# A change to a kernel

A Trainium2 kernel in raw Bass. Each change is traced through the code before it is run; then its result is given, and at the end why.

## The inputs

From the reference program:

~~~python
kernel_name = 'mk_macaron_d1_jaxref_r8_4f4652'
~~~

The reference program's inputs, by name, type and shape:

~~~text
L0_attn_x: float32 [4, 256, 256]
L0_attn_Wr: float32 [256, 256]
L0_attn_Wk: float32 [256, 256]
L0_attn_Wv: float32 [256, 256]
L0_attn_Wg: float32 [256, 256]
L0_attn_Wo: float32 [256, 256]
L0_attn_time_decay: float32 [16, 16]
L0_attn_time_first: float32 [16, 16]
L0_attn_tm_k: float32 [256]
L0_attn_tm_v: float32 [256]
L0_attn_tm_r: float32 [256]
L0_attn_tm_g: float32 [256]
L0_attn_ln_w: float32 [256]
L0_attn_ln_b: float32 [256]
L0_ffn_gate_weight: float32 [16, 256]
L0_ffn_e_score_correction_bias: float32 [16]
L0_ffn_gate_proj: float32 [16, 176, 256]
L0_ffn_up_proj: float32 [16, 176, 256]
L0_ffn_down_proj: float32 [16, 256, 176]
L0_ffn_shared_gate_w: float32 [352, 256]
L0_ffn_shared_up_w: float32 [352, 256]
L0_ffn_shared_down_w: float32 [256, 352]
~~~

## The kernel

This version passes the check below. Parts that the changes do not touch are left out, as marked.

~~~python
from contextlib import ExitStack
import concourse.bass as bass
import numpy as np
from concourse import mybir
F32 = mybir.dt.float32
F32R = mybir.dt.float32r
ALU = mybir.AluOpType
ACT = mybir.ActivationFunctionType
AX_X = mybir.AxisListType.X
P = 128
BATCH, SEQ, C = 4, 256, 256
TOKENS = BATCH * SEQ
HALVES = 2
N = TOKENS // HALVES
HB = BATCH // HALVES
K = C // P
HEADS, D = 16, 16
E, I, GROUPS, TOP_GROUPS, TOP_K, N_SHARED = 16, 176, 4, 2, 6, 2
ROUTE_SCALE = 2.5
EPS = 1e-5
SHARED_TILES = -(-I * N_SHARED // P)
EXPERT_TILES = E * I // P
TILES = SHARED_TILES + EXPERT_TILES
PASSES = 2 * HALVES
STEPS = PASSES * TILES
WCOLS = 2 * K * P + C
TT = N // P
UNITS = K * D
RAW, GR, DR = 3, 3, 6
BR, IR = 3, 4
CR = 3
PR, VR, SR = 3, 4, 3
DOWN_LAG = 3
GU = 2 * K * P
C_HEAD, C_IDENT, C_GATE = 0, P, 2 * P
C_BIAS = C_GATE + K * E
C_RSTE = C_BIAS + E
C_RSTG = C_RSTE + TT * E
C_PAR = C_RSTG + TT * GROUPS
PARAMS = ("time_decay", "time_first", "tm_v", "tm_k", "tm_r", "tm_g", "ln_w", "ln_b")
C_END = C_PAR + K * len(PARAMS)
MIX = ("v", "k", "r", "g")
AT_SPLIT, AT_NORM_B, AT_DECAY = 5, 10, 14
AT_NORM_A, AT_MIX, AT_UNITS, AT_PREP = 2, 3, 6, 7
SLOTS_PER_STEP, SCAN_LAG, READ_LAG, SUM_LAG = 3, 1, 2, 4
SLOTS = UNITS + SUM_LAG
V_AHEAD, CB_AHEAD = 4, 3
AT_OUT = AT_UNITS + -(-SLOTS // SLOTS_PER_STEP)
AT_HALF_OUT = AT_UNITS + (D - 1 + SUM_LAG) // SLOTS_PER_STEP + 1
AT_NORM_O, AT_NORM_F = AT_OUT + 1, AT_OUT + 3
assert AT_NORM_F + 3 < TILES
EARLY, MIDDLE, LATE = range(3)
def norm_places():
    places = {"f1": ((AT_NORM_B, LATE), (AT_NORM_B + 1, LATE))}
    for a in range(HALVES):
        at = TILES * (a + 1)
        places[f"a{a}"] = ((at + AT_NORM_A, EARLY), (at + AT_NORM_A, LATE))
        places[f"o{a}"] = ((at + AT_NORM_O, MIDDLE), (at + AT_NORM_O + 1, EARLY))
        places[f"f{a + 2}"] = ((at + AT_NORM_F, LATE), (at + AT_NORM_F + 1, LATE))
    return places
PLACES = norm_places()
ROUTE_AT = (-1, AT_NORM_B + 2, TILES + AT_NORM_F + 2, 2 * TILES + AT_NORM_F + 2)
def downs_at(s):
    p, t = divmod(s, TILES)
    if p and t == DOWN_LAG - 2:
        return (s - DOWN_LAG, s - DOWN_LAG + 1)
    if s < DOWN_LAG or p and t == DOWN_LAG - 1:
        return ()
    return (s - DOWN_LAG,)
def means_at(s, *where):
    return [n for n in PLACES if PLACES[n][0][0] == s and PLACES[n][0][1] in where]
def variances_at(s, *where):
    return [n for n in PLACES if PLACES[n][1][0] == s and PLACES[n][1][1] in where]
def routed_at(s):
    return ROUTE_AT.index(s) if s in ROUTE_AT else None
NORM = {"f0": 0, "f1": 1, "a0": 2, "o0": 3, "f2": 4, "a1": 5, "o1": 6, "f3": 7}
def macaron(nc, x_d, w_d, aw_d, c_d, sums_d, comb_d, out_d):
    ctx = ExitStack()
    with ctx:
        def sb(name, shape, dt=F32):
            return ctx.enter_context(nc.sbuf_tensor(name, shape, dt))
        def pb(name, shape):
            return ctx.enter_context(nc.psum_tensor(name, shape, F32))
        def sem(name):
            return ctx.enter_context(nc.semaphore(name))
        cst = sb("cst", [P, C_END])
        ones_c = sb("ones_c", [P, P])
        sum_j = sb("sum_j", [P, D, P])
        head_ones = cst[:, C_HEAD:C_HEAD + P]
        ident = cst[:, C_IDENT:C_IDENT + P]
        gate_t = cst[:, C_GATE:C_GATE + K * E].rearrange("p (k e) -> p k e", k=K)
        bias = cst[:, C_BIAS:C_BIAS + E]
        def par(name, k):
            at = C_PAR + K * PARAMS.index(name) + k
            return cst[:, at:at + 1]
        eps = sb("eps", [P, 1])
        lam = sb("lam", [P, K])
        decay = sb("decay", [P, K])
        decay_t = sb("decay_t", [P, K, N])
        early = sb("early", [P, (2 + PR) * N])
        assert (2 + PR) * N == 5 * K * C
        aw_raw = early[:].rearrange("p (m k c) -> p m k c", m=5, k=K)
        aw_hi = sb("aw_hi", [P, 5, K, C], F32R)
        aw_lo = sb("aw_lo", [P, 5, K, C], F32R)
        x = sb("x", [P, K, TOKENS])
        w_raw = sb("w_raw", [P, RAW, WCOLS])
        w_hi = sb("w_hi", [P, GR, GU], F32R)
        w_lo = sb("w_lo", [P, GR, GU], F32R)
        d_hi = sb("d_hi", [P, DR, C], F32R)
        d_lo = sb("d_lo", [P, DR, C], F32R)
        h_hi = sb("h_hi", [P, 2, K, N], F32R)
        h_lo = sb("h_lo", [P, 2, K, N], F32R)
        sil = sb("sil", [P, BR, N])
        inter = sb("inter", [P, BR, N])
        in_hi = sb("in_hi", [P, IR, N], F32R)
        in_lo = sb("in_lo", [P, IR, N], F32R)
        cb = sb("cb", [P, CR, N])
        var_t = sb("var_t", [P, N // 32, 32])
        sd = sb("sd", [P, N // 32])
        rsd = sb("rsd", [P, N // 32])
        rstd = sb("rstd", [P, N])
        score = sb("score", [P, TT, E])
        choice = sb("choice", [P, TT, E])
        pair = sb("pair", [P, 2, TT * GROUPS, 2])
        g4 = sb("g4", [P, 8, TT, GROUPS])
        g1 = sb("g1", [P, 8, TT])
        rt = sb("rt", [P, 5, TT, E])
        top8 = sb("top8", [P, TT, 8])
        comb = sb("comb", [P, TT, E])
        comb_t = sb("comb_t", [E, N])
        ha = sb("ha", [P, K, N])
        hf = ha
        xx = sb("xx", [P, K, N])
        xm = sb("xm", [P, 2, K, N])
        xc, sq = xm[:, 0], xm[:, 1]
        xm_hi = sb("xm_hi", [P, 2, K, N], F32R)
        xm_lo = sb("xm_lo", [P, 2, K, N], F32R)
# ... lines 138 to 144 left out
        Y = pb("Y", [P, K, N])
        G = [pb("G0", [P, N]), pb("G1", [P, N])]
        U = [pb("U0", [P, N]), pb("U1", [P, N])]
        A = [pb("A0", [P, N]), pb("A1", [P, N])]
        O = A[1]
# ... lines 150 to 181 left out
        def half_x(half):
            return x[:, :, half * N:(half + 1) * N]
        cb_count = {x: ((x % TILES - SHARED_TILES + 1) * P - 1) // I - (x % TILES - SHARED_TILES) * P // I + 1
                    for x in range(STEPS) if x % TILES >= SHARED_TILES}
        def cb_value(s):
            slot = experts_before(s) % CR
            return 16 * sum(c for x, c in cb_count.items() if x <= s and experts_before(x) % CR == slot)
        def over_k(ap):
            return ap.unsqueeze(1).broadcast_to([P, K, N])
        def experts_before(s):
            return s // TILES * EXPERT_TILES + max(0, s % TILES - SHARED_TILES)
        def is_expert(s):
            return s % TILES >= SHARED_TILES
        def slots_of(p, t):
            if p not in (1, 2) or not AT_UNITS <= t < AT_OUT:
                return ()
            first = (t - AT_UNITS) * SLOTS_PER_STEP
            return tuple(n for n in range(first, first + SLOTS_PER_STEP) if n < SLOTS)
        @block.sync
        def _(sp):
            sp.dma_start(half_x(0), x_d[:, :, 0:N]).then_inc(x_loaded[0], 16)
            def load_vb(a, n):
                i = UNITS * a + n
                if n >= UNITS:
                    return
                k, j = divmod(n, D)
                if i >= VR:
                    sp.wait_ge(kv_done, i - VR + 1)
                rows = proj["v"][j::D, k, :]
                sp.dma_start(vb[:, i % VR, :], rows.unsqueeze(1).broadcast_to([P // D, D, N])).then_inc(
                    vb_loaded[i % VR], 16)
            def pieces(s):
                first = (s % TILES - SHARED_TILES) * P
                at = first
                while at < first + P:
                    e = at // I
                    end = min((e + 1) * I, first + P)
                    yield e, at - first, end - first
                    at = end
            def load_cb(s):
                p, t = divmod(s, TILES)
                if s < 0 or not is_expert(s):
                    return
                if t == SHARED_TILES:
# ... lines 226 to 239 left out
            for s in range(STEPS + V_AHEAD):
                load_cb(s - CB_AHEAD)
                vp, vt = divmod(s - V_AHEAD, TILES)
                if vp in (1, 2) and vt == AT_UNITS:
                    sp.wait_ge(proj_out, K * (len(MIX) * (vp - 1) + 1))
                    for n in range(VR - 1):
# ... lines 246 to 266 left out
        def _(pool):
# ... lines 268 to 274 left out
            def split_w(s):
                pool.wait_ge(w_loaded[s % RAW], 16 * (s // RAW + 1))
                pool.wait_ge(w_hi_done, s + 1)
                if s >= GR:
                    pool.wait_ge(u_done, s - GR + 1)
                nc.gpsimd.tensor_tensor(w_lo[:, s % GR, :], w_raw[:, s % RAW, 0:GU],
                                        w_hi[:, s % GR, :].bitcast(F32), ALU.subtract).then_inc(w_lo_done, 1)
            def scale(s):
                n = experts_before(s)
                pool.wait_ge(sil_done, s + 1)
                pool.wait_ge(cb_loaded[n % CR], cb_value(s))
                nc.gpsimd.tensor_tensor(sil[:, s % BR, :], sil[:, s % BR, :], cb[:, n % CR, :],
                                        ALU.mult).then_inc(scaled_done, 1)
            def slot(a, n):
                n -= READ_LAG
                i = UNITS * a + n
                if 0 <= n < UNITS:
                    pool.wait_ge(r_masked, a + 1)
                    pool.wait_ge(scan_done, i + 1)
                    if i >= PR:
                        pool.wait_ge(red_done, i - PR + 1)
                    nc.gpsimd.tensor_tensor(rs[:, i % PR, :], proj["r"][:, n // D, :], state[:, i % SR, 0:N],
                                            ALU.mult).then_inc(rs_done, 1)
            def og_low(a, k):
                pool.wait_ge(og_hi_done, K * a + k + 1)
                nc.gpsimd.tensor_tensor(og_lo[:, k, :], og[:, k, :], og_hi[:, k, :].bitcast(F32),
                                        ALU.subtract).then_inc(og_lo_done, 1)
            split_w(0)
            split_w(1)
            for s in range(STEPS):
# ... lines 305 to 314 left out
                if p in (1, 2):
                    if t == AT_HALF_OUT:
                        og_low(a, 0)
                    if t == AT_OUT - 1:
                        og_low(a, 1)
        @block.scalar
        def _(act):
            act.dma_start(cst[:], c_d).then_inc(c_loaded, 16)
            def set_decay():
                act.wait_ge(c_loaded, 16)
                nc.scalar.activation(lam[:], cst[:, C_PAR:C_PAR + K], ACT.Exp).then_inc(lam_done, 1)
                act.wait_ge(lam_done, 1)
                nc.scalar.activation(decay[:], lam[:], ACT.Exp, scale=-1.0).then_inc(decay_done, 1)
            def norm_squares(n):
                for k in range(K):
                    act.wait_ge(ln_xc, K * n + k + 1)
                    nc.scalar.activation(sq[:, k, :], xc[:, k, :], ACT.Square).then_inc(ln_sq, 1)
            def norm_root(n):
                act.wait_ge(ln_turned, n + 1)
                if n:
                    act.wait_ge(ln_rsd, n)
                else:
                    act.wait_ge(eps_set, 1)
                nc.scalar.activation(sd[:], var_t[:, :, 0], ACT.Sqrt, bias=eps[:, 0:1]).then_inc(ln_sd, 1)
            def h_high(p):
                act.wait_ge(ln_h, NORM[f"f{p}"] + 1)
                if p >= 2:
                    act.wait_ge(u_done, (p - 1) * TILES)
                nc.scalar.copy(h_hi[:, p % 2], hf[:]).then_inc(h_hi_done, 1)
            def route(p):
                act.wait_ge(logits_done, p + 1)
                if p:
                    act.wait_ge(comb_done, p)
                nc.scalar.activation(score[:], A[0][:, 0:TT * E].rearrange("p (t e) -> p t e", t=TT),
                                     ACT.Tanh, scale=0.5).then_inc(tanh_done, 1)
            def route_out(p):
                act.wait_ge(comb_tr, p + 1)
                if p:
                    act.wait_ge(comb_stored, 16 * p)
                nc.scalar.copy(comb_t[:], A[1][0:E, :]).then_inc(comb_t_done, 1)
            def w_high(s):
                act.wait_ge(w_loaded[s % RAW], 16 * (s // RAW + 1))
                if s >= GR:
                    act.wait_ge(u_done, s - GR + 1)
                nc.scalar.copy(w_hi[:, s % GR, :], w_raw[:, s % RAW, 0:GU]).then_inc(w_hi_done, 1)
            def down_high(s):
                act.wait_ge(w_loaded[s % RAW], 16 * (s // RAW + 1))
                if s >= DR:
                    act.wait_ge(down_done, K * (s - DR + 1))
                nc.scalar.copy(d_hi[:, s % DR, :], w_raw[:, s % RAW, GU:WCOLS]).then_inc(d_hi_done, 1)
            def tile(s):
                act.wait_ge(g_done, s + 1)
                if s >= BR:
                    act.wait_ge(up_done, s - BR + 1)
                nc.scalar.activation(sil[:, s % BR, :], G[s % 2][:], ACT.Silu).then_inc(sil_done, 1)
            def tile_high(s):
                act.wait_ge(up_done, s + 1)
                if s >= IR:
                    act.wait_ge(down_done, K * (s - IR + 1))
                nc.scalar.copy(in_hi[:, s % IR, :], inter[:, s % BR, :]).then_inc(in_hi_done, 1)
            def mix_high(a, m):
                i = len(MIX) * a + m
                act.wait_ge(xm_done, 2 * (i + 1))
                if i >= 2:
                    act.wait_ge(proj_mm, K * (i - 1))
                if m < 2 and a:
                    act.wait_ge(wo_mm, K * a)
                nc.scalar.copy(xm_hi[:, m % 2], xm[:, m % 2]).then_inc(xm_hi_done, 1)
            def project_out(a, m):
                for k in range(K):
                    i = K * (len(MIX) * a + m) + k
                    act.wait_ge(proj_mm, i + 1)
                    if a:
                        act.wait_ge(o_gated, K)
                    func = ACT.Tanh if MIX[m] == "g" else ACT.Copy
                    nc.scalar.activation(proj[MIX[m]][:, k, :], A[k][:], func,
                                         scale=0.5 if MIX[m] == "g" else 1.0).then_inc(proj_out, 1)
            def og_high(a, k):
                act.wait_ge(o_gated, K * a + k + 1)
                nc.scalar.copy(og_hi[:, k, :], og[:, k, :]).then_inc(og_hi_done, 1)
            def y_copy(a):
                for k in range(K):
                    act.wait_ge(wo_mm, K * a + k + 1)
                    if a:
                        act.wait_ge(ln_xc, K * (NORM["o0"] + 1))
                    nc.scalar.copy(ysb[:, k, :], A[k][:]).then_inc(y_out, 1)
            set_decay()
            norm_squares(0)
            for s in range(2):
                w_high(s)
                down_high(s)
            norm_root(0)
            h_high(0)
            route(0)
            for s in range(STEPS):
                p, t = divmod(s, TILES)
                a = p - 1
                tile(s)
                if s:
                    tile_high(s - 1)
                for n in means_at(s, EARLY):
                    norm_squares(NORM[n])
                if s + 2 < STEPS:
                    w_high(s + 2)
                    down_high(s + 2)
                if p in (1, 2) and t in (AT_MIX + 2, AT_MIX + 3):
                    project_out(a, 2 * (t - AT_MIX - 2))
                if p in (1, 2) and t == AT_MIX + 2:
                    mix_high(a, 2)
                if p in (1, 2) and t == AT_MIX:
                    mix_high(a, 0)
                    mix_high(a, 1)
                if (q := routed_at(s - 3)) is not None:
                    route_out(q)
                for n in means_at(s, MIDDLE, LATE):
                    norm_squares(NORM[n])
                for n in variances_at(s, EARLY, LATE):
                    norm_root(NORM[n])
                    if n[0] == "f":
                        h_high(int(n[1]))
                if (q := routed_at(s)) is not None:
                    route(q)
                if p == 0:
                    if 0 <= t - AT_SPLIT < 5:
                        act.wait_ge(aw_loaded, 16)
                        nc.scalar.copy(aw_hi[:, t - AT_SPLIT], aw_raw[:, t - AT_SPLIT]).then_inc(aw_hi_done, 1)
                if p in (1, 2):
                    if t in (AT_MIX + 2, AT_MIX + 3):
                        project_out(a, 2 * (t - AT_MIX - 2) + 1)
                    if t == AT_MIX + 2:
                        mix_high(a, 3)
                    if t == AT_HALF_OUT:
                        og_high(a, 0)
                    if t == AT_OUT - 1:
                        og_high(a, 1)
                    if t == AT_OUT:
                        y_copy(a)
            tile_high(STEPS - 1)
        @block.vector
        def _(dve):
            steps = [0]
            def step(ins):
                steps[0] += 1
                ins.then_inc(route_step, 1)
            def so_far():
                dve.wait_ge(route_step, steps[0])
            def norm_source(name):
                kind, i = name[0], int(name[1])
                if kind == "o":
                    dve.wait_ge(y_out, K * (i + 1))
                    return ysb
                if kind == "a":
                    dve.wait_ge(ffn_added, K * (i + 1))
                elif i < 2:
                    dve.wait_ge(x_loaded[i], 16)
                else:
                    dve.wait_ge(att_added, K * (i - 1))
                return half_x(i % HALVES)
            def norm_sum(name):
                n, src = NORM[name], norm_source(name)
                if n:
                    dve.wait_ge(ln_var, n)
                nc.vector.tensor_tensor(sq[:, 0, :], src[:, 0, :], src[:, 1, :], ALU.add).then_inc(ln_sum, 1)
            def norm_center(name):
                n, src = NORM[name], norm_source(name)
                dve.wait_ge(ln_mean, n + 1)
                if n:
                    dve.wait_ge(ln_sq, K * n)
                    dve.wait_ge(ln_h, n)
                for k in range(K):
                    nc.vector.tensor_tensor(xc[:, k, :], src[:, k, :], A[0][:],
                                            ALU.subtract).then_inc(ln_xc, 1)
            def norm_square_sum(name):
                n = NORM[name]
                dve.wait_ge(ln_sq, K * (n + 1))
                nc.vector.tensor_tensor(sq[:, 0, :], sq[:, 0, :], sq[:, 1, :], ALU.add).then_inc(ln_sqsum, 1)
            def norm_turn(name):
                n = NORM[name]
                dve.wait_ge(ln_var, n + 1)
                if n:
                    dve.wait_ge(ln_sd, n)
                nc.vector.transpose(var_t[:].rearrange("p a b -> p (a b)"), A[1][:]).then_inc(ln_turned, 1)
            def norm_scale(name, dst):
                n = NORM[name]
                dve.wait_ge(ln_sd, n + 1)
                if n:
                    dve.wait_ge(ln_rstd, n)
                nc.vector.reciprocal(rsd[:], sd[:]).then_inc(ln_rsd, 1)
                dve.wait_ge(ln_rsd, n + 1)
                if n:
                    dve.wait_ge(ln_h, n)
                nc.vector.transpose(rstd[:].rearrange("p (a b) -> p a b", b=32),
                                    rsd[:].unsqueeze(2).broadcast_to([P, N // 32, 32])).then_inc(ln_rstd, 1)
                dve.wait_ge(ln_rstd, n + 1)
                dve.wait_ge(ln_xc, K * (n + 1))
                nc.vector.tensor_tensor(dst, xc, over_k(rstd[:]), ALU.mult).then_inc(ln_h, 1)
            def ffn_scale(p):
                if p:
                    dve.wait_ge(logits_done, p)
                    dve.wait_ge(h_hi_done, p)
                    dve.wait_ge(h_lo_done, p)
                norm_scale(f"f{p}", hf[:])
            def ffn_low(p):
                dve.wait_ge(h_hi_done, p + 1)
                if p >= 2:
                    dve.wait_ge(u_done, (p - 1) * TILES)
                nc.vector.tensor_tensor(h_lo[:, p % 2], hf[:], h_hi[:, p % 2].bitcast(F32),
                                        ALU.subtract).then_inc(h_lo_done, 1)
# ... lines 523 to 541 left out
            def choose_groups(p):
                dve.wait_ge(tanh_done, p + 1)
                if p:
                    dve.wait_ge(comb_done, p)
                step(nc.vector.tensor_scalar(score[:], score[:], 0.5, 0.5, ALU.mult, ALU.add))
                so_far()
                step(nc.vector.tensor_tensor(choice[:], score[:], bias.unsqueeze(1).broadcast_to([P, TT, E]),
                                             ALU.add))
                so_far()
                by_two = choice[:].rearrange("p t (g a b) -> p (t g) a b", g=GROUPS, b=2)
                step(nc.vector.tensor_tensor(pair[:, 0], by_two[:, :, :, 0], by_two[:, :, :, 1], ALU.max))
                step(nc.vector.tensor_tensor(pair[:, 1], by_two[:, :, :, 0], by_two[:, :, :, 1], ALU.min))
                so_far()
                flat4 = [g4[:, i].rearrange("p t g -> p (t g)") for i in range(8)]
                step(nc.vector.tensor_tensor(flat4[0], pair[:, 0, :, 0], pair[:, 0, :, 1], ALU.max))
                step(nc.vector.tensor_tensor(flat4[1], pair[:, 0, :, 0], pair[:, 0, :, 1], ALU.min))
                step(nc.vector.tensor_tensor(flat4[2], pair[:, 1, :, 0], pair[:, 1, :, 1], ALU.max))
                so_far()
                step(nc.vector.tensor_tensor(flat4[7], flat4[1], flat4[2], ALU.max))
                so_far()
                step(nc.vector.tensor_tensor(flat4[3], flat4[0], flat4[7], ALU.add))
                so_far()
                gs = g4[:, 3]
                a, b, c, d = (gs[:, :, i] for i in range(GROUPS))
                hi1, lo1, hi2, lo2, thr, cnt, hi, lo = (g1[:, i] for i in range(8))
                step(nc.vector.tensor_tensor(hi1, a, b, ALU.max))
                step(nc.vector.tensor_tensor(lo1, a, b, ALU.min))
                step(nc.vector.tensor_tensor(hi2, c, d, ALU.max))
                step(nc.vector.tensor_tensor(lo2, c, d, ALU.min))
                so_far()
                step(nc.vector.tensor_tensor(lo, lo1, lo2, ALU.max))
                step(nc.vector.tensor_tensor(hi, hi1, hi2, ALU.min))
                so_far()
                step(nc.vector.tensor_tensor(thr, hi, lo, ALU.max))
                so_far()
            def choose_experts(p):
                gs = g4[:, 3]
                top(gs, g1[:, 4], TOP_GROUPS, cst[:, C_RSTG:C_RSTG + TT * GROUPS], g4[:, 4], g4[:, 5],
                    g4[:, 6], g1[:, 5])
                so_far()
                in_group = g4[:, 4].rearrange("p t g -> p (t g)").unsqueeze(2).broadcast_to(
                    [P, TT * GROUPS, E // GROUPS])
                step(nc.vector.tensor_tensor(rt[:, 0].rearrange(by_expert, g=GROUPS),
                                             choice[:].rearrange(by_expert, g=GROUPS), in_group, ALU.mult))
                so_far()
                for tt in range(TT):
                    step(nc.vector.max(out=top8[:, tt, :], in_=rt[:, 0, tt, :]))
                so_far()
            def weigh_experts(p):
                top(rt[:, 0], top8[:, :, TOP_K - 1], TOP_K, cst[:, C_RSTE:C_RSTE + TT * E],
                    rt[:, 1], rt[:, 2], rt[:, 3], g1[:, 5])
                so_far()
                total, scale = g1[:, 5], g1[:, 6]
                step(nc.vector.tensor_tensor(rt[:, 4], rt[:, 1], score[:], ALU.mult))
                so_far()
                step(nc.vector.tensor_reduce(total, rt[:, 4], AX_X, ALU.add))
                so_far()
                step(nc.vector.tensor_scalar(total, total, 1e-20, None, ALU.add))
                so_far()
                step(nc.vector.reciprocal(scale, total))
                so_far()
                step(nc.vector.tensor_tensor(rt[:, 3], rt[:, 4], scale.unsqueeze(2).broadcast_to([P, TT, E]),
                                             ALU.mult))
                so_far()
                if p:
                    dve.wait_ge(comb_tr, p)
                nc.vector.tensor_scalar(comb[:], rt[:, 3], ROUTE_SCALE, None, ALU.mult).then_inc(comb_done, 1)
            def tile(s):
                if is_expert(s):
                    dve.wait_ge(scaled_done, experts_before(s) + 1)
                else:
                    dve.wait_ge(sil_done, s + 1)
                dve.wait_ge(u_done, s + 1)
                if s >= BR:
                    dve.wait_ge(in_lo_done, s - BR + 1)
                nc.vector.tensor_tensor(inter[:, s % BR, :], sil[:, s % BR, :], U[s % 2][:], ALU.mult).then_inc(up_done, 1)
            def down_low(s):
                dve.wait_ge(d_hi_done, s + 1)
                if s >= DR:
                    dve.wait_ge(down_done, K * (s - DR + 1))
                nc.vector.tensor_tensor(d_lo[:, s % DR, :], w_raw[:, s % RAW, GU:WCOLS],
                                        d_hi[:, s % DR, :].bitcast(F32), ALU.subtract).then_inc(d_lo_done, 1)
            def tile_low(s):
                dve.wait_ge(in_hi_done, s + 1)
                if s >= IR:
                    dve.wait_ge(down_done, K * (s - IR + 1))
                nc.vector.tensor_tensor(in_lo[:, s % IR, :], inter[:, s % BR, :],
                                        in_hi[:, s % IR, :].bitcast(F32), ALU.subtract).then_inc(in_lo_done, 1)
            def add_ffn(p):
                for k in range(K):
                    dve.wait_ge(down_done, K * ((p + 1) * TILES - 1) + k + 1)
                    xk = half_x(p % HALVES)[:, k, :]
                    nc.vector.scalar_tensor_tensor(out=xk, in0=Y[:, k, :], scalar=0.5, in1=xk, op0=ALU.mult,
                                                   op1=ALU.add).then_inc(ffn_added, 1)
            def shift(a):
                h4 = ha[:].rearrange("p k (b t) -> p (k b) t", t=SEQ)
                x4 = xx[:].rearrange("p k (b t) -> p (k b) t", t=SEQ)
                dve.wait_ge(ln_h, NORM[f"a{a}"] + 1)
                nc.vector.tensor_tensor(x4[:, :, 1:SEQ], h4[:, :, 0:SEQ - 1], h4[:, :, 1:SEQ],
                                        ALU.subtract).then_inc(xx_done, 1)
                nc.vector.tensor_tensor(x4[:, :, 0:1], h4[:, :, 1:2], h4[:, :, 0:1],
                                        ALU.subtract).then_inc(xx_done, 1)
            def mix(a, m):
                i = len(MIX) * a + m
                dve.wait_ge(xx_done, 2 * (a + 1))
                if i >= 2:
                    dve.wait_ge(xm_hi_done, i - 1)
                    dve.wait_ge(xm_lo_done, i - 1)
                if m == 1 and a:
                    dve.wait_ge(og_hi_done, K * a)
                    dve.wait_ge(og_lo_done, K * a)
# ... lines 653 to 656 left out
            def gate(a):
                dve.wait_ge(proj_out, K * len(MIX) * (a + 1))
                nc.vector.tensor_scalar(proj["g"][:], proj["g"][:], 0.5, 0.5, ALU.mult,
                                        ALU.add).then_inc(gate_sig, 1)
            def mix_low(a, m):
                i = len(MIX) * a + m
                dve.wait_ge(xm_hi_done, i + 1)
                if i >= 2:
                    dve.wait_ge(proj_mm, K * (i - 1))
                if m < 2 and a:
                    dve.wait_ge(wo_mm, K * a)
                nc.vector.tensor_tensor(xm_lo[:, m % 2], xm[:, m % 2], xm_hi[:, m % 2].bitcast(F32),
                                        ALU.subtract).then_inc(xm_lo_done, 1)
            def before_units(a):
                dve.wait_ge(proj_out, K * (len(MIX) * a + MIX.index("r") + 1))
                for k in range(K):
                    nc.vector.scalar_tensor_tensor(
                        out=xx[:, k, :], in0=proj["r"][:, k, :], scalar=par("time_first", k),
                        in1=proj["k"][:, k, :], op0=ALU.mult, op1=ALU.mult).then_inc(ruk_done, 1)
                dve.wait_ge(ruk_done, K * (a + 1))
                nc.vector.memset(proj["r"][:].rearrange("p k (b t) -> p (k b) t", t=SEQ)[:, :, 0:1],
                                 0.0).then_inc(r_masked, 1)
            def own_value(a, k):
                dve.wait_ge(diag_mm, K * a + k + 1)
                nc.vector.tensor_tensor(ha[:, k, :], A[0][:], proj["v"][:, k, :], ALU.mult).then_inc(diag_v, 1)
            def add_diag(a, k):
                i = K * a + k
                dve.wait_ge(red_done, UNITS * a + D * (k + 1))
                dve.wait_ge(diag_v, i + 1)
                nc.vector.tensor_tensor(ysb[:, k, :], O[:], ha[:, k, :], ALU.add).then_inc(o_added, 1)
                dve.wait_ge(o_added, i + 1)
                dve.wait_ge(gate_sig, a + 1)
                nc.vector.tensor_tensor(og[:, k, :], ysb[:, k, :], proj["g"][:, k, :],
                                        ALU.mult).then_inc(o_gated, 1)
            def scan(a, n):
                i = UNITS * a + n
                dve.wait_ge(kv_done, i + 1)
                if i >= SR:
                    dve.wait_ge(rs_done, i - SR + 1)
                nc.vector.tensor_tensor_scan(state[:, i % SR, 1:N + 1], decay_t[:, n // D, :], kv[:, i % 2, :],
                                             0.0, ALU.mult, ALU.add).then_inc(scan_done, 1)
            def outer(a, n):
                i = UNITS * a + n
                if n == 0:
                    dve.wait_ge(proj_out, K * (len(MIX) * a + MIX.index("k") + 1))
                dve.wait_ge(vb_loaded[i % VR], 16 * (i // VR + 1))
                if i >= 2:
                    dve.wait_ge(scan_done, i - 1)
                nc.vector.tensor_tensor(kv[:, i % 2, :], proj["k"][:, n // D, :], vb[:, i % VR, :],
                                        ALU.mult).then_inc(kv_done, 1)
            def slot(a, n):
                if 0 <= n - SCAN_LAG < UNITS:
                    scan(a, n - SCAN_LAG)
                if n < UNITS:
                    outer(a, n)
                if n == D - 1 + SUM_LAG:
                    add_diag(a, 0)
            def out_scale(a):
                norm_scale(f"o{a}", xx[:])
                dve.wait_ge(ln_h, NORM[f"o{a}"] + 1)
                for k in range(K):
                    nc.vector.tensor_scalar(ha[:, k, :], xx[:, k, :], par("ln_w", k), par("ln_b", k),
                                            ALU.mult, ALU.add).then_inc(z_step, 1)
                dve.wait_ge(z_step, K * (a + 1))
                for k in range(K):
                    xk = x[:, k, a * N:(a + 1) * N]
                    nc.vector.tensor_tensor(xk, xk, ha[:, k, :], ALU.add).then_inc(att_added, 1)
            def units_begin():
                dve.wait_ge(dt_done, K)
                dve.wait_ge(state0_set, 1)
                dve.wait_ge(aw_hi_done, 5)
                dve.wait_ge(aw_lo_done, 5)
            def attention_scale(a):
                if a:
                    dve.wait_ge(att_added, K * a)
                norm_scale(f"a{a}", ha[:])
                shift(a)
            def spread_decay():
                dve.wait_ge(decay_done, 1)
                dve.wait_ge(dt_set, 2)
                for k in range(K):
                    nc.vector.tensor_scalar(decay_t[:, k, :], decay_t[:, k, :], decay[:, k:k + 1], None,
                                            ALU.mult).then_inc(dt_done, 1)
            norm_sum("f0")
            norm_center("f0")
            norm_square_sum("f0")
            norm_turn("f0")
            ffn_scale(0)
            ffn_low(0)
            down_low(0)
            down_low(1)
            choose_groups(0)
            for s in range(STEPS):
                p, t = divmod(s, TILES)
                a, slots = p - 1, slots_of(p, t)
                if p in (1, 2) and t == AT_UNITS:
                    units_begin()
                for n in slots[:2]:
                    slot(a, n)
                if t == DOWN_LAG - 2 and p:
                    add_ffn(p - 1)
                    if p in (1, 2):
                        norm_sum(f"a{a}")
                for n in means_at(s, EARLY, MIDDLE, LATE):
                    if n[0] == "o":
                        norm_sum(n)
                    norm_center(n)
                for n in means_at(s, EARLY):
                    norm_square_sum(n)
                for n in variances_at(s, EARLY, LATE):
                    norm_turn(n)
                    if n[0] == "f":
                        ffn_scale(int(n[1]))
                    elif n[0] == "o":
                        out_scale(a)
                        norm_sum(f"f{p + 1}")
                    else:
                        attention_scale(a)
                if (q := routed_at(s - 1)) is not None:
                    choose_experts(q)
                if p in (1, 2) and t == AT_MIX:
                    mix(a, 0)
                    mix(a, 1)
                tile(s)
                if p in (1, 2) and t == AT_UNITS:
                    before_units(a)
                for n in slots[2:]:
                    slot(a, n)
                for n in means_at(s, MIDDLE, LATE):
                    norm_square_sum(n)
                if s + 2 < STEPS:
                    down_low(s + 2)
                if s:
                    tile_low(s - 1)
                for n in variances_at(s, LATE):
                    if n[0] == "f":
                        ffn_low(int(n[1]))
                if (q := routed_at(s)) is not None:
                    choose_groups(q)
                if (q := routed_at(s - 1)) is not None:
                    weigh_experts(q)
                if p == 0:
                    if t == AT_NORM_B - 1:
                        norm_sum("f1")
                    if 0 <= t - AT_SPLIT < 5:
                        m = t - AT_SPLIT
                        dve.wait_ge(aw_hi_done, m + 1)
                        nc.vector.tensor_tensor(aw_lo[:, m], aw_raw[:, m], aw_hi[:, m].bitcast(F32),
                                                ALU.subtract).then_inc(aw_lo_done, 1)
                    if t == AT_DECAY:
                        spread_decay()
                if p in (1, 2):
                    if t == AT_MIX:
                        mix_low(a, 0)
                        mix_low(a, 1)
                    if t == AT_MIX + 1:
                        mix(a, 2)
                        mix(a, 3)
                    if t == AT_MIX + 2:
                        mix_low(a, 2)
                        mix_low(a, 3)
                    if t == AT_PREP:
                        gate(a)
                    if AT_PREP <= t < AT_PREP + K:
                        own_value(a, t - AT_PREP)
                    if t == AT_OUT - 1:
                        add_diag(a, 1)
            tile_low(STEPS - 1)
            add_ffn(PASSES - 1)
        @block.tensor
        def _(pe):
            def three(out, w_h, w_l, m_h, m_l, first, last):
                nc.tensor.matmul(out, w_h, m_h, start=first, stop=False)
                nc.tensor.matmul(out, w_l, m_h, start=False, stop=False)
                return nc.tensor.matmul(out, w_h, m_l, start=False, stop=last)
            def norm_mean(name):
                n = NORM[name]
                pe.wait_ge(ln_sum, n + 1)
                if n:
                    pe.wait_ge(ln_xc, K * n)
                nc.tensor.matmul(A[0][:], ones_c[:], sq[:, 0, :], start=True, stop=True).then_inc(ln_mean, 1)
            def norm_var(name):
                n = NORM[name]
                pe.wait_ge(ln_sqsum, n + 1)
                if n:
                    pe.wait_ge(ln_turned, n)
                nc.tensor.matmul(A[1][:], ones_c[:], sq[:, 0, :], start=True, stop=True).then_inc(ln_var, 1)
            def logits(p):
                pe.wait_ge(ln_h, NORM[f"f{p}"] + 1)
                for tt in range(TT):
                    for k in range(K):
                        mm = nc.tensor.matmul(A[0][:, tt * E:(tt + 1) * E], hf[:, k, tt * P:(tt + 1) * P],
                                              gate_t[:, k, :], start=(k == 0), stop=(k == K - 1))
                mm.then_inc(logits_done, 1)
            def turn_comb(p):
                pe.wait_ge(ln_turned, NORM[f"f{p}"] + 1)
                pe.wait_ge(comb_done, p + 1)
                for tt in range(TT):
                    mm = nc.tensor.transpose(A[1][0:E, tt * P:(tt + 1) * P], comb[:, tt], ident)
                mm.then_inc(comb_tr, 1)
            def gate_up(s, gu):
                p = s // TILES
                bank, done, free = ((G, g_done, sil_done), (U, u_done, up_done))[gu]
                pe.wait_ge(w_lo_done, s + 1)
                if s % TILES == 0:
                    pe.wait_ge(h_hi_done, p + 1)
                    pe.wait_ge(h_lo_done, p + 1)
                if s >= 2:
                    pe.wait_ge(free, s - 1)
                for k in range(K):
                    at = (gu * K + k) * P
                    mm = three(bank[s % 2][:], w_hi[:, s % GR, at:at + P], w_lo[:, s % GR, at:at + P],
                               h_hi[:, p % 2, k, :], h_lo[:, p % 2, k, :], k == 0, k == K - 1)
                mm.then_inc(done, 1)
            def down(s):
                p, t = divmod(s, TILES)
                pe.wait_ge(d_lo_done, s + 1)
                pe.wait_ge(in_hi_done, s + 1)
                pe.wait_ge(in_lo_done, s + 1)
                if t == 0 and p:
                    pe.wait_ge(ffn_added, K * p)
                for c in range(K):
                    cols = slice(c * P, (c + 1) * P)
                    mm = three(Y[:, c, :], d_hi[:, s % DR, cols], d_lo[:, s % DR, cols],
                               in_hi[:, s % IR, :], in_lo[:, s % IR, :], t == 0, t == TILES - 1)
                    mm.then_inc(down_done, 1)
            def project(a, m):
                i = len(MIX) * a + m
                pe.wait_ge(xm_hi_done, i + 1)
                pe.wait_ge(xm_lo_done, i + 1)
                pe.wait_ge(aw_lo_done, m + 1)
                for c in range(K):
                    if m == 0:
                        pe.wait_ge(ln_turned, NORM[f"a{a}"] + 1)
                    else:
                        pe.wait_ge(proj_out, K * (i - 1) + c + 1)
                    for k in range(K):
                        cols = slice(c * P, (c + 1) * P)
                        mm = three(A[c][:], aw_hi[:, m, k, cols], aw_lo[:, m, k, cols],
                                   xm_hi[:, m % 2, k, :], xm_lo[:, m % 2, k, :], k == 0, k == K - 1)
                    mm.then_inc(proj_mm, 1)
            def diag(a, k):
                pe.wait_ge(sum_loaded, 16)
                pe.wait_ge(ruk_done, K * a + k + 1)
                pe.wait_ge(proj_out, K * len(MIX) * (a + 1))
                if k:
                    pe.wait_ge(diag_v, K * a + k)
                nc.tensor.matmul(A[0][:], head_ones, xx[:, k, :], start=True, stop=True).then_inc(diag_mm, 1)
            def slot(a, n):
                n -= SUM_LAG
                if not 0 <= n < UNITS:
                    return
                i = UNITS * a + n
                k, j = divmod(n, D)
                pe.wait_ge(rs_done, i + 1)
                if j == 0:
                    pe.wait_ge(sum_loaded, 16)
                    pe.wait_ge(proj_out, K * len(MIX) * (a + 1))
                    if k:
                        pe.wait_ge(o_added, K * a + k)
                nc.tensor.matmul(O[:], sum_j[:, j, :], rs[:, i % PR, :], start=(j == 0),
                                 stop=(j == D - 1)).then_inc(red_done, 1)
            def out_project(a):
                pe.wait_ge(diag_v, K * (a + 1))
                for k in range(K):
                    pe.wait_ge(og_hi_done, K * a + k + 1)
                    pe.wait_ge(og_lo_done, K * a + k + 1)
                    for c in range(K):
                        cols = slice(c * P, (c + 1) * P)
                        if c:
                            pe.wait_ge(o_added, K * (a + 1))
                        mm = three(A[c][:], aw_hi[:, 4, k, cols], aw_lo[:, 4, k, cols],
                                   og_hi[:, k, :], og_lo[:, k, :], k == 0, k == K - 1)
                        if k == K - 1:
                            mm.then_inc(wo_mm, 1)
            def others(s, where):
                p, t = divmod(s, TILES)
                a = p - 1
                for n in means_at(s, where):
                    if n[0] != "o":
                        pe.wait_ge(tanh_done, p + 1)
                    norm_mean(n)
                for n in variances_at(s, where):
                    if n[0] != "o":
                        pe.wait_ge(comb_t_done, p + 1)
                    norm_var(n)
                if where == LATE and (q := routed_at(s)) is not None:
                    logits(q)
                if where == MIDDLE and (q := routed_at(s - 3)) is not None:
                    turn_comb(q)
                if where != EARLY and p in (1, 2) and t in (AT_MIX + 2, AT_MIX + 3):
                    project(a, 2 * (t - AT_MIX - 2) + (where == LATE))
                if where == LATE and p in (1, 2):
                    if AT_PREP <= t < AT_PREP + K:
                        diag(a, t - AT_PREP)
                    if t == AT_OUT:
                        out_project(a)
            pe.wait_ge(ones_set, 1)
            norm_mean("f0")
            norm_var("f0")
            pe.wait_ge(c_loaded, 16)
            logits(0)
            for s in range(STEPS + DOWN_LAG - 1):
                p, t = divmod(s, TILES)
                a, slots = p - 1, slots_of(p, t)
                if s < STEPS:
                    gate_up(s, 0)
                    others(s, EARLY)
                for n in slots[:1]:
                    slot(a, n)
                for d in downs_at(s):
                    down(d)
                if s >= STEPS:
                    continue
                others(s, MIDDLE)
                for n in slots[1:2]:
                    slot(a, n)
                gate_up(s, 1)
                for n in slots[2:]:
                    slot(a, n)
                others(s, LATE)
def constants():
    c = np.zeros((P, C_END), np.float32)
    head = np.arange(P) // D
    c[:, C_HEAD:C_HEAD + P] = head[:, None] == head[None, :]
    c[:, C_IDENT:C_IDENT + P] = np.eye(P)
    sums = np.zeros((P, D, P), np.float32)
    for j in range(D):
        sums[:, j, :] = (head[:, None] == head[None, :]) & (np.arange(P) % D == j)[None, :]
    c[:, C_RSTE:C_RSTE + TT * E] = np.arange(TT * E) % E != 0
    c[:, C_RSTG:C_RSTG + TT * GROUPS] = np.arange(TT * GROUPS) % GROUPS != 0
    return c, sums
def kernel(**inputs):
    import concourse.bacc as bacc
    from concourse.bass_utils import run_bass_kernel_spmd
    a = {n.removeprefix("L0_"): np.asarray(v) for n, v in inputs.items()}
    x = np.ascontiguousarray(a["attn_x"].reshape(TOKENS, K, P).transpose(2, 1, 0))
    pad = np.zeros((SHARED_TILES * P - I * N_SHARED, C), np.float32)
    def rows(shared, routed):
        return np.concatenate([shared, pad, routed.reshape(E * I, C)])
    gate = rows(a["ffn_shared_gate_w"], a["ffn_gate_proj"]).reshape(TILES, P, K, P).transpose(0, 3, 2, 1)
    up = rows(a["ffn_shared_up_w"], a["ffn_up_proj"]).reshape(TILES, P, K, P).transpose(0, 3, 2, 1)
    down = rows(a["ffn_shared_down_w"].T, a["ffn_down_proj"].transpose(0, 2, 1)).reshape(TILES, P, C)
    w = np.concatenate([gate.reshape(TILES, P, K * P), up.reshape(TILES, P, K * P), down], axis=2)
    aw = np.stack([a[f"attn_W{m}"].T.reshape(K, P, C).transpose(1, 0, 2) for m in (*MIX, "o")], axis=1)
    c, sums = constants()
    c[:, C_GATE:C_GATE + K * E] = a["ffn_gate_weight"].T.reshape(K, P, E).transpose(1, 0, 2).reshape(P, K * E)
    c[:, C_BIAS:C_BIAS + E] = a["ffn_e_score_correction_bias"]
    for n, name in enumerate(PARAMS):
        c[:, C_PAR + K * n:C_PAR + K * (n + 1)] = a[f"attn_{name}"].reshape(K, P).T
    nc = bacc.Bacc("TRN2", target_bir_lowering=False, num_devices=1)
    arrays, args = {}, []
    for name, v in (("x", x), ("w", w), ("aw", aw), ("consts", c), ("sums", sums)):
        v = np.ascontiguousarray(v)
        arrays[f"in_{name}_dram"] = v
        args.append(nc.dram_tensor(f"in_{name}_dram", v.shape, mybir.dt.from_np(v.dtype), kind="ExternalInput").ap())
    args.append(nc.dram_tensor("comb_dram", (E, N), F32, kind="Internal").ap())
    args.append(nc.dram_tensor("out_0_dram", (P, K, TOKENS), F32, kind="ExternalOutput").ap())
    macaron(nc, *args)
    r = run_bass_kernel_spmd(nc, [arrays], core_ids=[0])
    out = r.results[0]["out_0_dram"]
    return np.ascontiguousarray(out.transpose(2, 1, 0)).reshape(BATCH, SEQ, C)
~~~

## The check

Each version is built for the chip and then run in the instruction-level simulator with its race detector on. The run must end, and the outputs must be finite and agree with the reference within bounds. A version can fail by a data race, a semaphore race, a deadlock, NaN or inf, wrong values, a read of memory that it has not written, or a refusal by the build. The simulator fills memory that was never written with NaN and refuses most reads of bytes that still belong to an earlier tile.

## Change 1, to the kernel above

~~~diff
--- before.py
+++ after.py
@@ -41,25 +41,25 @@
 C_END = C_PAR + K * len(PARAMS)
 MIX = ("v", "k", "r", "g")
 AT_SPLIT, AT_NORM_B, AT_DECAY = 5, 10, 14
-AT_NORM_A, AT_MIX, AT_UNITS, AT_PREP = 2, 3, 6, 7
-SLOTS_PER_STEP, SCAN_LAG, READ_LAG, SUM_LAG = 3, 1, 2, 4
+AT_NORM_A, AT_MIX, AT_UNITS, AT_PREP = 2, 4, 7, 8
+SLOTS_PER_STEP, SCAN_LAG, READ_LAG, SUM_LAG = 4, 1, 2, 4
 SLOTS = UNITS + SUM_LAG
 V_AHEAD, CB_AHEAD = 4, 3
 AT_OUT = AT_UNITS + -(-SLOTS // SLOTS_PER_STEP)
 AT_HALF_OUT = AT_UNITS + (D - 1 + SUM_LAG) // SLOTS_PER_STEP + 1
-AT_NORM_O, AT_NORM_F = AT_OUT + 1, AT_OUT + 3
-assert AT_NORM_F + 3 < TILES
+AT_NORM_O, AT_NORM_F = AT_OUT + 1, AT_OUT + 4
+assert AT_NORM_F + 2 < TILES
 EARLY, MIDDLE, LATE = range(3)
 def norm_places():
     places = {"f1": ((AT_NORM_B, LATE), (AT_NORM_B + 1, LATE))}
     for a in range(HALVES):
         at = TILES * (a + 1)
-        places[f"a{a}"] = ((at + AT_NORM_A, EARLY), (at + AT_NORM_A, LATE))
-        places[f"o{a}"] = ((at + AT_NORM_O, MIDDLE), (at + AT_NORM_O + 1, EARLY))
+        places[f"a{a}"] = ((at + AT_NORM_A, EARLY), (at + AT_NORM_A + 1, MIDDLE))
+        places[f"o{a}"] = ((at + AT_NORM_O, LATE), (at + AT_NORM_O + 1, LATE))
         places[f"f{a + 2}"] = ((at + AT_NORM_F, LATE), (at + AT_NORM_F + 1, LATE))
     return places
 PLACES = norm_places()
-ROUTE_AT = (-1, AT_NORM_B + 2, TILES + AT_NORM_F + 2, 2 * TILES + AT_NORM_F + 2)
+ROUTE_AT = (-2, AT_NORM_B + 2, TILES + AT_NORM_F + 2, 2 * TILES + AT_NORM_F + 2)
 def downs_at(s):
     p, t = divmod(s, TILES)
     if p and t == DOWN_LAG - 2:
@@ -421,19 +421,19 @@
                     project_out(a, 2 * (t - AT_MIX - 2))
                 if p in (1, 2) and t == AT_MIX + 2:
                     mix_high(a, 2)
+                for n in means_at(s, MIDDLE, LATE):
+                    norm_squares(NORM[n])
+                for n in variances_at(s, EARLY, MIDDLE, LATE):
+                    norm_root(NORM[n])
+                    if n[0] == "f":
+                        h_high(int(n[1]))
                 if p in (1, 2) and t == AT_MIX:
                     mix_high(a, 0)
                     mix_high(a, 1)
-                if (q := routed_at(s - 3)) is not None:
-                    route_out(q)
-                for n in means_at(s, MIDDLE, LATE):
-                    norm_squares(NORM[n])
-                for n in variances_at(s, EARLY, LATE):
-                    norm_root(NORM[n])
-                    if n[0] == "f":
-                        h_high(int(n[1]))
                 if (q := routed_at(s)) is not None:
                     route(q)
+                if (q := routed_at(s - 4)) is not None:
+                    route_out(q)
                 if p == 0:
                     if 0 <= t - AT_SPLIT < 5:
                         act.wait_ge(aw_loaded, 16)
@@ -746,6 +746,7 @@
             down_low(0)
             down_low(1)
             choose_groups(0)
+            choose_experts(0)
             for s in range(STEPS):
                 p, t = divmod(s, TILES)
                 a, slots = p - 1, slots_of(p, t)
@@ -753,6 +754,8 @@
                     units_begin()
                 for n in slots[:2]:
                     slot(a, n)
+                if s:
+                    tile_low(s - 1)
                 if t == DOWN_LAG - 2 and p:
                     add_ffn(p - 1)
                     if p in (1, 2):
@@ -761,9 +764,7 @@
                     if n[0] == "o":
                         norm_sum(n)
                     norm_center(n)
-                for n in means_at(s, EARLY):
-                    norm_square_sum(n)
-                for n in variances_at(s, EARLY, LATE):
+                for n in variances_at(s, EARLY, MIDDLE, LATE):
                     norm_turn(n)
                     if n[0] == "f":
                         ffn_scale(int(n[1]))
@@ -782,18 +783,16 @@
                     before_units(a)
                 for n in slots[2:]:
                     slot(a, n)
-                for n in means_at(s, MIDDLE, LATE):
+                for n in means_at(s, EARLY, MIDDLE, LATE):
                     norm_square_sum(n)
                 if s + 2 < STEPS:
                     down_low(s + 2)
-                if s:
-                    tile_low(s - 1)
-                for n in variances_at(s, LATE):
+                for n in variances_at(s, EARLY, MIDDLE, LATE):
                     if n[0] == "f":
                         ffn_low(int(n[1]))
                 if (q := routed_at(s)) is not None:
                     choose_groups(q)
-                if (q := routed_at(s - 1)) is not None:
+                if (q := routed_at(s - 2)) is not None:
                     weigh_experts(q)
                 if p == 0:
                     if t == AT_NORM_B - 1:
@@ -942,7 +941,7 @@
                     norm_var(n)
                 if where == LATE and (q := routed_at(s)) is not None:
                     logits(q)
-                if where == MIDDLE and (q := routed_at(s - 3)) is not None:
+                if where == MIDDLE and (q := routed_at(s - 4)) is not None:
                     turn_comb(q)
                 if where != EARLY and p in (1, 2) and t in (AT_MIX + 2, AT_MIX + 3):
                     project(a, 2 * (t - AT_MIX - 2) + (where == LATE))
~~~

### Trace

1. The diff in order.
- Constants: `AT_MIX, AT_UNITS, AT_PREP` go to 4, 7, 8; `SLOTS_PER_STEP` 3 to 4; `AT_NORM_F` to `AT_OUT + 4`; the assert is relaxed.
- `norm_places`: the a-norm variance moves to the next step MIDDLE; the o-norm mean and variance move to LATE. Banks A[0], A[1], buffers sq, xc.
- `ROUTE_AT[0]` becomes -2.
- ACT: `mix_high(a, 0/1)` goes after the norm roots; MIDDLE variances are added; `route_out` runs at `s - 4`.
- DVE: `choose_experts(0)` is added before the loop; `tile_low(s - 1)` is hoisted above `tile(s)`; every `norm_square_sum` follows `tile`; `weigh_experts` runs at `s - 2`.
- PE: `turn_comb` at `s - 4`.

2. Numbers. TILES = 3 + 22 = 25, STEPS = 100, UNITS = 32, SLOTS = 36. AT_OUT = 7 + 9 = 16; AT_HALF_OUT = 7 + 19//4 + 1 = 12. AT_NORM_O = 17, AT_NORM_F = 20; 22 < 25 holds. ROUTE_AT = (-2, 12, 47, 72). No buffer changes size.

3. Routing. Does q = 0 run each stage once? `choose_groups(0)` and `choose_experts(0)` run before the loop, and `routed_at(-1)` no longer gives q = 0. `weigh_experts(0)` runs at s = 0, `turn_comb(0)` and `route_out(0)` at s = 2. For q = 1 the steps are 12, 13, 14, 16; q = 2: 47, 48, 49, 51; q = 3: 72, 73, 74, 76. `choose_groups` ends with `so_far()`, so the back-to-back call reads finished g4 and g1. Between choose and weigh no other code writes rt, top8 or score; the next `route` waits `comb_done`. The body of `top` is left out, but it is not changed.

4. Does the later turn collide in A[1]? At s = 51 `turn_comb(2)` waits `ln_turned` 5 and `comb_done` 3. The a1 variance at s = 53 waits `comb_t_done` 3, which ACT raises in step 51. First expert step of pass 2 is 53, and pass 3's is 78 against 76. The store lies in `load_cb`, partly left out; turns for passes 2 and 3 stay at 51 and 76, as the old constants also give.

5. The a0 norm. DVE 26: `add_ffn(0)`, `norm_sum`. PE 27 EARLY: mean after `ln_sum` 3 and `tanh_done` 2. DVE 27: `norm_center`, then `tile(27)`, then `norm_square_sum`, waiting `ln_sq` 6 from ACT 27. PE 28 MIDDLE: `norm_var` waits `ln_sqsum` 3, before `gate_up(28, 1)`. Could DVE 27 need that `gate_up`? `tile(27)` needs `u_done` 28, raised in PE step 27. DVE 28 then turns and scales; ACT 28 runs `norm_root` because MIDDLE was added on both engines. Mix at s = 29 overwrites xm, which holds xc and sq, only after `norm_scale`'s waits and `ln_var`. No cycle and no overlap here.

6. `tile_low(s - 1)` ahead of `tile(s)`. It waits `in_hi_done` s, raised by ACT `tile_high(s - 1)` after ACT `tile(s)`, which needs `g_done` s + 1. Can PE stand in front of `gate_up(s, 0)` on something DVE step s still has to give? The LATE waits of step s - 1 are among the candidates. At 42 the o mean wants `ln_sum`, given by DVE 42 after `tile_low(41)`, and `tile_low(41)` wants `gate_up(42, 0)`, already behind PE. At 43 `norm_var` wants `ln_sqsum` from DVE 42. At 41 `out_project` wants `o_added` from DVE 40. ACT's end-of-step waits (`og_high`, `y_copy`) depend on those same finished steps. Inter is protected by `in_lo_done`, which rises earlier now. Each dependency points backwards.

7. The o norm and f2. DVE 42: `norm_sum(o0)` waits `y_out` 2, so sq is overwritten after `wo_mm`, and that follows `og_hi_done` and `og_lo_done`, even if og shares xm (that alias is left out). `norm_center` waits PE LATE 42, after `gate_up(42, 1)`, whose need is `up_done` 41. DVE 43 turns, scales, adds to x, then `norm_sum("f2")` with `ln_var` 4 met. Mean at 45, variance at 46, h_hi and h_lo by 46; `gate_up(50, 0)` waits for them.

8. Projection. `project` m = 0, 1 at 31 and m = 2, 3 at 32; DVE mixes 2 and 3 at 30, `mix_low` at 31. `AT_UNITS` is still `AT_MIX + 3`. `outer(0, 0)` at 32 needs `proj_out` 4, from ACT 31. `before_units` at 32 needs 6, from PE MIDDLE 32. Both are reachable.

9. Four slots per step. Slots run 0-3 at t = 7 through 32-35 at t = 15. DVE does `[:2]` before `tile`, two after; PE one, one, two. Does the fourth deadlock? Pool slot 3 (unit 1) needs `scan_done` 2, given by DVE slot 2 after `tile(32)`, which needs `scale(32)`. Pool's step order is left out. In the old code slot 2 was already waiting in the first step for `r_masked`, set after `tile`, so at least slot index 2 had to follow scale; index 3 comes after it in any ascending list.

10. Middle trip, slots 16-19 at s = 36. DVE slot 19 does `scan(18)` (`rs_done` 16), `outer(19)`, then `add_diag(0, 0)` waiting `red_done` 16. PE slot 19 sums unit 15 after `gate_up(36, 1)`, wanting `rs_done` 16 from Pool slot 17, wanting `red_done` 13 from PE slot 16 earlier in the step. All complete without DVE `add_diag`. PE slot 20 at 37 starts O again behind `o_added` 1, so the bank is read first. `og_low`/`og_high` at t = 12 follow `o_gated`. Also PE slot 4, first of step 33, waits `proj_out` 8 from ACT's end of step 32, before O takes A[1].

11. Last trip: slot 35 at t = 15 gives `red_done` 32 on PE; DVE `add_diag(0, 1)` closes step 40; `out_project` is LATE 41. V loads: unit i waits `kv_done` i - 3; if a step's last load is unit first + 6, it needs `outer(first + 2)`, which does not need later loads. The SP loop is partly left out.

12. Second half: `scan` i = 34 wants `rs_done` 32, all from the first half, so no new cycle. DVE tail: step 99 does `tile_low(98)`, then `tile_low(99)` after the loop; counts are kept.

13. Weighing: the riskiest new access is the reuse of O by slot 20 right after slot 19; `pe.wait_ge(o_added, K * a + k)` closes it. The riskiest new order is the hoisted `tile_low`, which closes as traced. Residual doubt sits in the unseen Pool and SP loops. The forecast is a pass.

Verdict before the run: it passes the check (chance of passing: 84 in 100).

### Result

The version passed the check.

## Why change 1 passed

A near version deadlocked:

~~~text
DeadlockException: Deadlock detected!
simulate(): machine quiescent with 7 timeline(s) still parked — deadlock:
  Core 0: ACT waits for DVE, DVE waits for ACT.
  Core 0: ACT is stuck at I-2059 (TensorCopy, kernel.py:382): xm_done (Sem154) is 0 and must be >= 2. DVE I-3544 (TensorScalarPtr, kernel.py:654) would add 1, but comes 8 instructions after I-3532, where DVE is stuck; 15 more instructions would add to it.
  Core 0: DVE is stuck at I-3532 (EventSemaphore, just before kernel.py:502): ln_sd (Sem128) is 2 and must be >= 3. ACT I-2064 (Activation, kernel.py:338) would add 1, but comes 4 instructions after I-2059, where ACT is stuck; 5 more instructions would add to it.
[cut]
~~~

From that version to this one (the hunks that bear on the fault; 3 others are left out):

~~~diff
--- before.py
+++ after.py
@@ -42,12 +42,12 @@
 MIX = ("v", "k", "r", "g")
 AT_SPLIT, AT_NORM_B, AT_DECAY = 5, 10, 14
-AT_NORM_A, AT_MIX, AT_UNITS, AT_PREP = 2, 3, 6, 7
-SLOTS_PER_STEP, SCAN_LAG, READ_LAG, SUM_LAG = 3, 1, 2, 4
+AT_NORM_A, AT_MIX, AT_UNITS, AT_PREP = 2, 4, 7, 8
+SLOTS_PER_STEP, SCAN_LAG, READ_LAG, SUM_LAG = 4, 1, 2, 4
 SLOTS = UNITS + SUM_LAG
 V_AHEAD, CB_AHEAD = 4, 3
 AT_OUT = AT_UNITS + -(-SLOTS // SLOTS_PER_STEP)
 AT_HALF_OUT = AT_UNITS + (D - 1 + SUM_LAG) // SLOTS_PER_STEP + 1
-AT_NORM_O, AT_NORM_F = AT_OUT + 1, AT_OUT + 3
-assert AT_NORM_F + 3 < TILES
+AT_NORM_O, AT_NORM_F = AT_OUT + 1, AT_OUT + 4
+assert AT_NORM_F + 2 < TILES
 EARLY, MIDDLE, LATE = range(3)
 def norm_places():
@@ -55,6 +55,6 @@
     for a in range(HALVES):
         at = TILES * (a + 1)
-        places[f"a{a}"] = ((at + AT_NORM_A, EARLY), (at + AT_NORM_A + 1, EARLY))
-        places[f"o{a}"] = ((at + AT_NORM_O, MIDDLE), (at + AT_NORM_O + 1, EARLY))
+        places[f"a{a}"] = ((at + AT_NORM_A, EARLY), (at + AT_NORM_A + 1, MIDDLE))
+        places[f"o{a}"] = ((at + AT_NORM_O, LATE), (at + AT_NORM_O + 1, LATE))
         places[f"f{a + 2}"] = ((at + AT_NORM_F, LATE), (at + AT_NORM_F + 1, LATE))
     return places
@@ -422,16 +422,16 @@
                 if p in (1, 2) and t == AT_MIX + 2:
                     mix_high(a, 2)
+                for n in means_at(s, MIDDLE, LATE):
+                    norm_squares(NORM[n])
+                for n in variances_at(s, EARLY, MIDDLE, LATE):
+                    norm_root(NORM[n])
+                    if n[0] == "f":
+                        h_high(int(n[1]))
                 if p in (1, 2) and t == AT_MIX:
                     mix_high(a, 0)
                     mix_high(a, 1)
-                for n in means_at(s, MIDDLE, LATE):
-                    norm_squares(NORM[n])
-                for n in variances_at(s, EARLY, LATE):
-                    norm_root(NORM[n])
-                    if n[0] == "f":
-                        h_high(int(n[1]))
                 if (q := routed_at(s)) is not None:
                     route(q)
-                if (q := routed_at(s - 3)) is not None:
+                if (q := routed_at(s - 4)) is not None:
                     route_out(q)
                 if p == 0:
~~~

The place most likely to break was the a-norm root on ACT against the first mix. DVE `norm_scale` waits `dve.wait_ge(ln_sd, n + 1)`; the mix comes after it on DVE, and ACT's `mix_high` waits `act.wait_ge(xm_done, 2 * (i + 1))`.

The near version had `AT_MIX` 3 and the variance at `AT_NORM_A + 1`, also 3. In that step ACT ran `mix_high(a, 0)` ahead of `norm_root`. The message names both sides: ACT at `xm_done` 0, needing 2; DVE at `ln_sd` 2, needing 3, which is a0 (`NORM` 2). The root, I-2064, lay behind ACT's I-2059, and the mix, I-3544, behind DVE's I-3532.

Here `AT_MIX` is 4, so the variance (s = 28) and the mix (s = 29) fall in different steps, and `norm_root` also stands before `mix_high` on ACT. Either difference would likely break this cycle. Before the change the old ACT order was safe because the variance sat at step 2 (LATE) and the mix at 3.

The deciding rule comes from the code and the message: each engine's in-order stream must not wait on a result that needs a later instruction of its own stream.

On a chip. No chip run of this version is shown, and a pass in the simulator leaves that open.

The trace in hindsight. Step 5 decides: it puts the variance at 28 and the mix at 29, and notes that ACT 28 runs `norm_root`. It does not name the ACT order of `norm_root` and `mix_high`, on which the near version died; step 1 lists that move, and the two steps that step 5 gives already put the root first.

Step 13 is false: "the riskiest new access is the reuse of O by slot 20 right after slot 19". Three slots per step already gave 18, 19, 20 in one step, so slot 20 followed slot 19 before the change.

Step 9 inferred Pool's order; steps 3, 4, 7 and 11 touch left-out code. The pass settles the Pool and SP doubts for the simulator.

To carry over. When a norm's variance or its consumer moves to another step, compare on each in-order engine the wait for the consumer's result with the instruction that feeds the producer, above all where both land in one step.
